# A change to a kernel

A Trainium2 kernel in raw Bass. Each change is traced through the code before it is run; then its result is given, and at the end why.

## The inputs

From the reference program:

~~~python
kernel_name = 'mk_recurrent_d1_jaxref_r4_57ef6a'
~~~

The reference program's inputs, by name, type and shape:

~~~text
L0_attn_x: float32 [4, 1024, 256]
L0_attn_Wq: float32 [256, 1024]
L0_attn_bq: float32 [1024]
L0_attn_Wkv: float32 [256, 256]
L0_attn_bkv: float32 [256]
L0_attn_Wo: float32 [1024, 256]
L0_ffn_router_w: float32 [256, 8]
L0_ffn_router_b: float32 [8]
L0_ffn_w1: float32 [8, 256, 1024]
L0_ffn_b1: float32 [8, 1024]
L0_ffn_w2: float32 [8, 1024, 256]
L0_ffn_b2: float32 [8, 256]
~~~

## The kernel

This version passes the check below. Parts that the changes do not touch are left out, as marked.

~~~python
from contextlib import ExitStack
import numpy as np
import concourse.bass as bass
from concourse import mybir
F32, F16, BF16, I32, U32 = (mybir.dt.float32, mybir.dt.float16, mybir.dt.bfloat16, mybir.dt.int32,
                            mybir.dt.uint32)
ALU, ACT, AX = mybir.AluOpType, mybir.ActivationFunctionType, mybir.AxisListType
ds = bass.ds
P = 128
WS = 64.0
EPS = 1e-5
MASKED = -3.0e38
FAR = -3.0e38
HEADS, HD = 8, 128
# ... lines 15 to 50 left out
def build(nc, x, wq, bq, wkv, bkv, wo, rw, rb, w1, b1, w2, b2, cst, pe, out):
    NB_, T, D = x.shape
    N = NB_ * T
    NT = N // P
    E, _, H = w1.shape
    DC, HT = D // P, H // P
# ... lines 57 to 59 left out
    UNITS = 2 * N // P + E - 1
    NBLK = UNITS - TWIN
    C_TH, C_BL = C_E + E, C_E + E + 2 * MOST
    C_FU = C_BL + UNITS
    C_LN, C_TK = C_FU + NBLK, C_FU + NBLK + P
    C_TRI = C_TK + NT
    TRI = (NT + 1) * E
    CW = C_TRI + NT * E // P * TRI
    SC = float(HD) ** -0.25
    SLOTS = UNITS * P
    W1, W2 = DC * H, HT * D
    WE = 2 * W1 + 2 * W2
    B_Q, B_K = E * HT, E * HT + HEADS
    PIECES = 8
# ... lines 74 to 77 left out
    xp_d = nc.dram_tensor("xn_split", (N, 2 * D), F16, kind="Internal").ap()
    xp_v = xp_d.rearrange("(n p) d -> p n d", p=P)
    rows_d = nc.dram_tensor("expert_rows", (SLOTS, 2 * D), F16, kind="Internal").ap()
    y_d = nc.dram_tensor("expert_outputs", (SLOTS, D), F32, kind="Internal").ap()
    y_v = y_d.rearrange("(k p) d -> p k d", p=P)
    xT_d = nc.dram_tensor("xn_turned", (NB_ - 1, P, QT * 2 * DC * P), F16, kind="Internal").ap()
    wo_d = nc.dram_tensor("wo_split", (P, 2, HEADS, D), F16, kind="Internal").ap()
    def tensors(ctx):
        def pb(name, shape, dt):
            return ctx.enter_context(nc.psum_tensor(name, shape, dt))
        def sem(name):
            return ctx.enter_context(nc.semaphore(name))
        return pb, sem
# ... lines 91 to 95 left out
    bias = kept.take("bias", [P, E * HT + HEADS + 2], F32)
    id16 = kept.take("id16", [P, P], F16)
# ... lines 98 to 100 left out
    wkv_p = kept.take("wkv_p", [P, 2, DC, 2 * HD], F16)
# ... lines 102 to 104 left out
    rowx = [moe.take(f"rowx{i}", [P, 2 * D], F16) for i in range(4)]
    bxT = [moe.take(f"bxT{i}", [P, 2, 2 * DC, P], F16) for i in range(3)]
    table_at = moe.at - 2 * 2 * 2 * DC * P * 2
    w_at = moe.at
    w_p = moe.take("w_p", [P, E * WE], F16)
    y = [moe.take(f"y{i}", [P, 2, D], F32) for i in range(3)]
    wo_b = moe.take("wo_b", [P, 2, 2, D], F16)
# ... lines 112 to 117 left out
    x_all = raw.take("a_x_all", [P, NT, D], F32)
# ... lines 119 to 122 left out
    xTb_next = top.take("xTb_next", [P, QT, 2 * DC, P], F16)
    wq_late = top.take("wq_late", [P, 2 * DC * HEADS * HD], F16)
# ... lines 125 to 136 left out
    ld = [whole.enter_context(nc.semaphore(f"rows_in{i}")) for i in range(3)]
    eu_ = whole.enter_context(nc.semaphore("e_up"))
# ... lines 139 to 162 left out
    def load(eng, n):
        if n >= 3:
            eng.wait_ge(eu_, 4 * (n - 3) + 4)
        for t, m in enumerate(places_of(n)):
# ... lines 167 to 170 left out
    def stage(eng, p):
# ... lines 172 to 178 left out
        elif p >= WO:
            eng.dma_start(pair, wo[(p - WO) * 2 * P:(p - WO + 1) * 2 * P, :].rearrange("(g p) d -> p g d", p=P)).then_inc(wl[p % 2], 16)
        elif p >= WQ:
            eng.dma_start(flat, wq[c * P:(c + 1) * P, g * 512:(g + 1) * 512]).then_inc(wl[p % 2], 16)
        elif part < 4:
# ... lines 184 to 186 left out
    def halves(p):
# ... lines 188 to 192 left out
        if p >= WQ:
            at = part // 2 * HEADS * HD + part % 2 * 512
            low = DC * HEADS * HD
            return wq_late[:, at:at + 512], wq_late[:, low + at:low + at + 512], 0
# ... lines 197 to 202 left out
    def split(eng, p):
# ... lines 204 to 210 left out
        eng.tensor_scalar(full, full, WS, 1.0, ALU.mult, ALU.mult).then_inc(ws_, 1)
# ... lines 212 to 214 left out
        eng.tensor_tensor(lo, full, hi, ALU.subtract).then_inc(wd_, 1)
# ... lines 216 to 218 left out
    def first_low(eng, q):
        hi, lo, _ = halves(q)
        eng.wait_ge(wh0_, q + 1)
        eng.scalar_tensor_tensor(lo, raw_of(q), WS, hi, ALU.mult, ALU.subtract).then_inc(wd_, 1)
# ... lines 223 to 231 left out
GROUP_OF = {u: (i, sum(w + 1 for w in g[:g.index(u)]) * P) for i, g in enumerate(GROUPS) for u in g}
TURNED_ORDER = (1, 3, 0, 2, 4)
GROUP_AT = {i: sum(2 * (u + 1) for g in TURNED_ORDER[:x] for u in GROUPS[g]) for x, i in enumerate(TURNED_ORDER)}
# ... lines 235 to 237 left out
class Jobs:
    def __init__(self, heads):
        self.at, self.order, self.bank = {}, [], []
        for k in range(5 * heads):
            n, i = k // 5, k % 5
            b = n // HEADS
            job, bank = None, "J"
            if n == 0:
                job, bank = (("V", 0, 0), ("V", 0, 1), ("Q", 2, 0), ("Q", 2, 1), None)[i], ("J", "O0", "O1", "J", "")[i]
            elif i in (0, 2) and n + 2 < heads:
                job = ("Q", n + 2, i // 2)
            elif i == 1 and n % HEADS >= 4 and HEADS * (b + 1) < heads:
                job, bank = ("KKVV"[n % HEADS - 4], b + 1, n % 2), "S"
            if job:
                self.at[k] = len(self.order)
                self.order.append(job)
                self.bank.append(bank)
    def issued(self, k):
        return sum(1 for s in self.at if s < k)
    def turned(self, q):
        return sum(1 for p in range(q + 1) if self.order[p][0] != "V")
    def freed(self, q):
        return max((p + 1 for p in range(q) if self.bank[p] == self.bank[q]), default=0)
    def count(self, kind, m):
        return self.order.index((kind, m, 1)) + 1
def routing(v, ctx, sem, psU):
    T, QT, D, DC, E, NT, NBLK, UNITS, MOST, TWIN = (v[k] for k in ("T", "QT", "D", "DC", "E", "NT", "NBLK", "UNITS", "MOST", "TWIN"))
    SC, HT, PIECES, CW, C_TH, C_BL, C_FU, C_LN, C_TK, C_TRI, TRI = (v[k] for k in ("SC", "HT", "PIECES", "CW", "C_TH", "C_BL", "C_FU", "C_LN", "C_TK", "C_TRI", "TRI"))
    pos, who, gate, blk_e, bias, id16, idb, maskb, pe_sb = (v[k] for k in (
        "pos", "who", "gate", "blk_e", "bias", "id16", "idb", "maskb", "pe_sb"))
    xf, xp_v, xT_d, xTb_next, xs_, wh0_, halves = (v[k] for k in ("xf", "xp_v", "xT_d", "xTb_next", "xs_", "wh0_", "halves"))
# ... lines 269 to 275 stand in the diff
    w_raw = v["w_raw"]
    def sb(name, shape, dt):
        return area.take("a_" + name, shape, dt)
    c_sb = sb("tables", [P, CW], F32)
    x_all = v["x_all"]
    xp = sb("xp", [P, NT, 2, D], F16)
    xT = sb("xT", [P, NT - QT, 2 * DC, P], F16)
    dead = Arena(v["nc"], v["x_at"])
    oh_r = dead.take("a_oh_r", [P, CHUNKS, P, PER], F16)
    assert dead.at <= v["x_at"] + NT * D * 2
    oh_q = sb("oh_q", [P, CHUNKS, UNITS, PER], F16)
    L, L2, slot = (sb(s, [P, NT, E], F32) for s in ("L", "L2", "slot"))
    both, oh = (sb(s, [P, 2, NT, E], F32) for s in ("both", "oh"))
    cand, oh0, oh1 = both[:, 0], oh[:, 0], oh[:, 1]
    tri16 = sb("tri16", [P, PARTS, TRI], F16)
    tot16 = sb("tot16", [P, PARTS * P], F16)
    over = Arena(v["nc"], v["table_at"])
    lane16 = over.take("a_lane16", [P, P, PER], F16)
    unit16 = over.take("a_unit16", [P, UNITS, PER], F16)
    assert over.at <= v["w_at"]
    ids16 = sb("ids16", [P, NT], F16)
    r16 = sb("r16", [P, COLS], F16)
    q16 = sb("q16", [P, COLS], F16)
    up16 = sb("up16", [P, P], F16)
    one16 = sb("one16", [P, P], F16)
    brow = sb("brow", [ROWS, P], F32)
    rbb = sb("rbb", [P, E], F32)
    eps = sb("eps", [P, 1], F32)
    rw_s = sb("rw_s", [P, DC, E], F32)
    rw_p = sb("rw_p", [P, 2, DC, E], F16)
    st = sb("st", [P, NT, 6], F32)
    mv = sb("mv", [P, NT, 2], F32)
    rs = sb("rs", [P, 4, NT], F32)
    M16 = sb("M16", [P, NT * E], F16)
    m_ = [sb(f"m{i}", [P, NT], F32) for i in range(2)]
    at_ = sb("at", [P, 2, NT], F32)
    ix = [at_[:, i] for i in range(2)]
    ex = sb("ex", [P, 3, NT], F32)
    se = [sb(f"scane{i}", [P, 2, E], F32) for i in range(2)]
    nbl = sb("nbl", [P, 2, E], F32)
    q_i = sb("q_i", [P, 2, NT], U32)
    cmpb = sb("cmpb", [P, max(NBLK, 2 * MOST) * E], F32)
    bf = sb("bf", [P, 2, NBLK], F32)
    ends, lim, move, last = (sb(s, [P, E], F32) for s in ("ends", "lim", "move", "last"))
    first = sb("first", [P, 1], F32)
    assert area.at <= v["top_at"]
    lanes, units, ids = c_sb[:, C_LN:C_LN + P], c_sb[:, C_BL:C_BL + UNITS], c_sb[:, C_TK:C_TK + NT]
    flat = [psU[i][:, :, :].rearrange("p a n -> p (a n)") for i in range(6)]
    turn_bank, psX, psJ = flat[:4], flat[4], flat[5]
    psL = psX[:, 0:NT * E]
# ... lines 326 to 331 stand in the diff
    (s_b, s_bz, s_rh, s_rl, s_lg, s_ch, s_pos, s_diff, s_pick, s_tot, s_t16, s_cnt, s_e, s_oh, s_sp) = map(sem, (
        "bias_turned", "bias_kept", "rw_hi", "rw_lo", "logits", "chain", "slots_known",
        "top_diff", "picked", "totals", "totals_kept", "counted", "exp_diff", "one_hot", "slots_placed"))
    def before(p, some):
        return sum(1 for i in range(p + 1) if i in some)
# ... lines 337 to 354 stand in the diff
                        at = (4 * t + 2 * h + c) * P
                        mm = eng.transpose(bank[:, at:at + P], xp[:, 2 * p + t, h, c * P:(c + 1) * P], id16[:, :])
# ... lines 357 to 364 stand in the diff
                    for c in range(DC):
                        mm = eng.matmul(psL[:, t * E:(t + 1) * E], turned(p)[:, i, 2 * a + c, :], rw_p[:, b, c, :],
                                        start=(k == 0), stop=(k == 3 * DC - 1))
                        k += 1
            if p == TWOS - 1:
                mm.then_inc(s_lg, 1)
        def counts():
            eng.wait_ge(s_one, 1)
            eng.wait_ge(s_pick, 1)
            for h in range(PARTS):
                mm = eng.matmul(psJ[:, h * P:(h + 1) * P], M16[:, h * P:(h + 1) * P], one16[:, :], start=True, stop=True)
            mm.then_inc(s_tot, 1)
            eng.wait_ge(s_tab, 4)
            eng.wait_ge(s_t16, 1)
            for h in range(PARTS):
                eng.matmul(psR, tot16[:, h * P:(h + 1) * P], tri16[:, h, :], start=(h == 0), stop=False)
            eng.matmul(psR[:, 0:NT * E], up16[:, :], M16[:, :], start=False, stop=True).then_inc(s_cnt, 1)
        def place(s):
            eng.wait_ge(s_oh, s + 1)
            for j in range(PER):
                mm = eng.matmul(psJ[:, 0:UNITS], oh_r[:, s, :, j], oh_q[:, s, :, j],
                                start=(s == 0 and j == 0), stop=(s == CHUNKS - 1 and j == PER - 1))
# ... lines 387 to 399 stand in the diff
        counts()
        for s in range(CHUNKS):
# ... lines 402 to 413 stand in the diff
        eng.dma_start(c_sb[:, 0:C_TRI], cst[:, 0:C_TRI]).then_inc(s_c, 16)
        for dst, src in ((rw_s[:, :, :], rw.rearrange("(c p) e -> p c e", p=P)),
                         (rbb[:, :], rb.partition_broadcast(P)),
                         (brow[0:E * HT, :], b1.rearrange("e (h p) -> (e h) p", p=P)),
                         (brow[E * HT:E * HT + HEADS, :], bq.rearrange("(h p) -> h p", p=P)),
                         (brow[E * HT + HEADS:, :], bkv.rearrange("(h p) -> h p", p=P))):
            eng.dma_start(dst, src).then_inc(s_br, 16)
        eng.dma_start(c_sb[:, C_TRI:], cst[:, C_TRI:]).then_inc(s_ct, 16)
        eng.wait_ge(s_z, 1)
        eng.activation(ex[:, 2, 0:1], eps[:, :], ACT.Sqrt)
        eng.wait_ge(s_c, 16)
        for dst, src in ((id16[:, :], c_sb[:, 0:P]), (idb[:, :], c_sb[:, 0:P]), (maskb[:, :], c_sb[:, P:2 * P]),
                         (up16[:, :], c_sb[:, 2 * P:3 * P])):
# ... lines 427 to 449 stand in the diff
                         (unit16[:, :, :], units.unsqueeze(2).to_broadcast([P, UNITS, PER])), (ids16[:, :], ids)):
            eng.activation(dst, src, ACT.Copy).then_inc(s_tab, 1)
        for q in range(PIECES):
            weights(q)
        eng.wait_ge(s_diff, 1)
        eng.activation(ex[:, 0, :], ex[:, 2, :], ACT.Exp).then_inc(s_e, 1)
        for q in range(PIECES, 2 * PIECES):
            weights(q)
        eng.dma_start(pe_sb[:, :], pe).then_inc(s_pe, 16)
        eng.wait_ge(s_pe, 16)
    def on_vector(eng):
        n_ch = [0]
        def step(ins):
            n_ch[0] += 1
            ins.then_inc(s_ch, 1)
        def link(ins):
            step(ins)
            eng.wait_ge(s_ch, n_ch[0])
        def stats(g):
            eng.wait_ge(s_x[g], 16)
            for n in range(4 * g, 4 * g + 4):
                eng.bn_stats(st[:, n, :], x_all[:, n, :]).then_inc(s_bn, 1)
        def variance(n1, sl):
            eng.wait_ge(s_bn, n1)
            step(eng.tensor_tensor(mv[:, sl, 0], st[:, sl, 1], st[:, sl, 4], ALU.add))
            step(eng.tensor_tensor(rs[:, 1, sl], st[:, sl, 1], st[:, sl, 4], ALU.subtract))
            link(eng.tensor_tensor(rs[:, 2, sl], st[:, sl, 2], st[:, sl, 5], ALU.add))
            step(eng.tensor_scalar(mv[:, sl, 0], mv[:, sl, 0], 0.5, None, ALU.mult))
            link(eng.tensor_tensor(rs[:, 1, sl], rs[:, 1, sl], rs[:, 1, sl], ALU.mult))
            link(eng.tensor_scalar(rs[:, 1, sl], rs[:, 1, sl], 0.25, None, ALU.mult))
            eng.scalar_tensor_tensor(mv[:, sl, 1], rs[:, 2, sl], 1.0 / D, rs[:, 1, sl], ALU.mult, ALU.add).then_inc(s_var, 1)
        def rstd(k, sl):
            eng.wait_ge(s_sd, k)
            step(eng.tensor_scalar(rs[:, 1, sl], mv[:, sl, 1], EPS, None, ALU.add))
            link(eng.reciprocal(rs[:, 2, sl], rs[:, 0, sl]))
            link(eng.tensor_tensor(rs[:, 3, sl], rs[:, 2, sl], rs[:, 2, sl], ALU.mult))
            link(eng.tensor_tensor(rs[:, 3, sl], rs[:, 3, sl], rs[:, 1, sl], ALU.mult))
            link(eng.tensor_scalar(rs[:, 3, sl], rs[:, 3, sl], -0.5, 1.5, ALU.mult, ALU.add))
            eng.tensor_tensor(rs[:, 0, sl], rs[:, 2, sl], rs[:, 3, sl], ALU.mult).then_inc(s_rs, 1)
            eng.wait_ge(s_rs, k)
        def normal(p):
            for t in (2 * p, 2 * p + 1):
                a = eng.tensor_scalar(x_all[:, t, :], x_all[:, t, :], mv[:, t, 0:1], rs[:, 0, t:t + 1], ALU.subtract, ALU.mult)
            a.then_inc(s_xn, 1)
        def low(p):
            sl = slice(2 * p, 2 * p + 2)
# ... lines 496 to 508 stand in the diff
        cnt = psR[:, NT * E:(NT + 1) * E]
        def choose(i):
            src, hot = ((L, oh0), (L2, oh1))[i]
            if i == 0:
                eng.wait_ge(s_lg, 1)
                link(eng.scalar_tensor_tensor(L[:, :, :], psL.rearrange("p (n e) -> p n e", e=E), 1.0 / WS,
                                              rbb[:, :].unsqueeze(1).to_broadcast([P, NT, E]), ALU.mult, ALU.add))
            link(eng.tensor_reduce(m_[i][:, :], src[:, :, :], AX.X, ALU.max))
            link(eng.tensor_tensor(cand[:, :, :], src[:, :, :], wide_e(m_[i][:, :]), ALU.is_lt))
            link(eng.scalar_tensor_tensor(cand[:, :, :], cand[:, :, :], float(E), numbers, ALU.mult, ALU.add))
            link(eng.tensor_reduce(ix[i][:, :], cand[:, :, :], AX.X, ALU.min))
            link(eng.tensor_tensor(hot[:, :, :], numbers, wide_e(ix[i][:, :]), ALU.is_equal))
            if i == 0:
                link(eng.scalar_tensor_tensor(L2[:, :, :], oh0[:, :, :], FAR, L[:, :, :], ALU.mult, ALU.add))
            else:
                eng.tensor_tensor(M16[:, :].rearrange("p (n e) -> p n e", e=E), oh0[:, :, :], oh1[:, :, :],
                                  ALU.add).then_inc(s_pick, 1)
                eng.tensor_tensor(ex[:, 2, :], m_[1][:, :], m_[0][:, :], ALU.subtract).then_inc(s_diff, 1)
        def gates():
            eng.wait_ge(s_e, 1)
            link(eng.tensor_scalar(ex[:, 1, :], ex[:, 0, :], 1.0, None, ALU.add))
            link(eng.reciprocal(gate[:, 0, :], ex[:, 1, :]))
            step(eng.tensor_tensor(gate[:, 1, :], ex[:, 0, :], gate[:, 0, :], ALU.mult))
        def blocks():
            cm = cmpb[:, 0:2 * MOST * E].rearrange("p (j e k) -> p j e k", j=2, e=E)
            eng.wait_ge(s_cnt, 1)
            for j in range(2):
                link(eng.tensor_tensor(cm[:, j], c_sb[:, C_TH + j * MOST:C_TH + (j + 1) * MOST].unsqueeze(1).to_broadcast([P, E, MOST]),
                                       cnt.unsqueeze(2).to_broadcast([P, E, MOST]), ALU.is_lt))
            link(eng.tensor_reduce(nbl[:, :, :], cm, AX.X, ALU.add))
            link(eng.tensor_tensor(nbl[:, 0, :], nbl[:, 0, :], nbl[:, 1, :], ALU.subtract))
# ... lines 540 to 543 left out
            step(eng.tensor_scalar(first[:, :], se[1][:, 1, E - 1:E], 2.0, 2.0 * TWIN, ALU.mult, ALU.max))
            step(eng.tensor_scalar(ends[:, :], se[1][:, 1, :], 2.0, None, ALU.mult))
            step(eng.tensor_scalar(lim[:, :], nbl[:, 1, :], float(BLK), None, ALU.mult))
            link(eng.tensor_tensor(se[0][:, :, :], se[1][:, :, :], nbl[:, :, :], ALU.subtract))
            link(eng.scalar_tensor_tensor(move[:, :], se[0][:, 0, :], first[:, :], ends[:, :], ALU.add, ALU.subtract))
        def ranks():
# ... lines 550 to 552 left out
            step(eng.scalar_tensor_tensor(slot[:, :, :], row(se[0][:, 1, :]), float(BLK), rank, ALU.mult, ALU.add))
            link(eng.tensor_tensor(cand[:, :, :], rank, row(lim[:, :]), ALU.is_ge))
            link(eng.tensor_tensor(cand[:, :, :], cand[:, :, :], row(move[:, :]), ALU.mult))
            link(eng.scalar_tensor_tensor(slot[:, :, :], cand[:, :, :], float(P), slot[:, :, :], ALU.mult, ALU.add))
        def slots():
            link(eng.tensor_tensor(both[:, :, :, :], oh[:, :, :, :], slot[:, :, :].unsqueeze(1).to_broadcast([P, 2, NT, E]), ALU.mult))
            link(eng.tensor_reduce(at_[:, :, :], both[:, :, :, :], AX.X, ALU.add))
            link(eng.tensor_copy(pos[:, :, :], at_[:, :, :]))
            link(eng.tensor_scalar(q_i[:, :, :], pos[:, :, :], 7, None, ALU.logical_shift_right))
            link(eng.tensor_copy(q16[:, :], q_i[:, :, :].rearrange("p i n -> p (i n)")))
            eng.scalar_tensor_tensor(r16[:, :], q16[:, :], -float(P), at_[:, :, :].rearrange("p i n -> p (i n)"),
                                     ALU.mult, ALU.add).then_inc(s_pos, 1)
            eng.wait_ge(s_pos, 1)
        def owners():
            cb = cmpb[:, 0:NBLK * E].rearrange("p (k e) -> p k e", e=E)
            ones = NBLK - TWIN
            step(eng.tensor_scalar(last[:, :], se[1][:, 0, :], first[:, :], None, ALU.add))
            link(eng.tensor_tensor(cb, c_sb[:, C_FU:C_FU + NBLK].unsqueeze(2).to_broadcast([P, NBLK, E]),
                                   ends[:, :].unsqueeze(1).to_broadcast([P, NBLK, E]), ALU.is_ge))
            link(eng.tensor_reduce(bf[:, 0, :], cb, AX.X, ALU.add))
            link(eng.tensor_tensor(cb[:, 0:ones], c_sb[:, C_FU + TWIN:C_FU + NBLK].unsqueeze(2).to_broadcast([P, ones, E]),
                                   last[:, :].unsqueeze(1).to_broadcast([P, ones, E]), ALU.is_ge))
            step(eng.tensor_reduce(bf[:, 1, TWIN:], cb[:, 0:ones], AX.X, ALU.add))
            link(eng.scalar_tensor_tensor(bf[:, 0, :], bf[:, 0, :], float(E), bf[:, 0, :], ALU.is_lt, ALU.mult))
            link(eng.tensor_tensor(bf[:, 0, TWIN:], bf[:, 0, TWIN:], bf[:, 1, TWIN:], ALU.add))
            eng.tensor_scalar(blk_e[:, :], bf[:, 0, :], float(E - 1), None, ALU.min).then_inc(v["own_"], 1)
        def one_hots(s):
            at = slice(s * PER, (s + 1) * PER)
            step(eng.tensor_tensor(oh_r[:, s], lane16[:, :, :], r16[:, at].unsqueeze(1).to_broadcast([P, P, PER]), ALU.is_equal))
            link(eng.tensor_tensor(oh_q[:, s], unit16[:, :, :], q16[:, at].unsqueeze(1).to_broadcast([P, UNITS, PER]),
                                   ALU.is_equal))
            c = s * PER % NT
            eng.tensor_tensor(oh_q[:, s], oh_q[:, s], ids16[:, c:c + PER].unsqueeze(1).to_broadcast([P, UNITS, PER]),
                              ALU.mult).then_inc(s_oh, 1)
        for g in range(4):
            stats(g)
# ... lines 589 to 613 stand in the diff
        eng.tensor_copy(tot16[:, :], psJ[:, 0:PARTS * P]).then_inc(s_t16, 1)
        gates()
        blocks()
        ranks()
        slots()
        eng.wait_ge(s_tab, 4)
        for s in range(CHUNKS):
            one_hots(s)
        eng.wait_ge(s_sp, 1)
        eng.tensor_scalar(who[:, :], psJ[:, 0:UNITS], float(T * 2), None, ALU.add).then_inc(v["who_"], 1)
        owners()
        for q in range(PIECES):
            v["first_low"](eng, q)
# ... lines 627 to 632 stand in the diff
            v["gather"](eng, n)
    def on_sync(eng):
        for g in range(LOADS):
            eng.dma_start(x_all[:, 4 * g:4 * g + 4, :], xf[:, 4 * g:4 * g + 4, :]).then_inc(s_x[g], 16)
        eng.wait_ge(s_x[5], 16)
# ... lines 638 to 643 stand in the diff
        low_done(eng, TWOS - 1)
        eng.dma_start(w_raw[1][:, 0:4, :].rearrange("p (c g) n -> p c (g n)", c=DC), w1[1].rearrange("(c p) n -> p c n", p=P)).then_inc(s_w[2], 16)
        eng.dma_start(w_raw[1][:, 4:8, :].rearrange("p q (g d) -> p (q g) d", d=D), w2[1].rearrange("(g p) d -> p g d", p=P)).then_inc(s_w[3], 16)
# ... lines 647 to 652 stand in the diff
            eng.dma_start(xT_d[b], xT[:, b * QT:(b + 1) * QT].rearrange("p t h n -> p (t h n)")).then_inc(v["xk_"], 16)
        for n in range(2):
            v["straight"](eng, n)
    return on_tensor, on_scalar, on_vector, on_gpsimd, on_sync
def experts(v, ctx, sem, psU, psY):
    D, DC, E, HT, H, W1, W2, WE, NBLK, UNITS = (v[k] for k in ("D", "DC", "E", "HT", "H", "W1", "W2", "WE", "NBLK", "UNITS"))
    blk_e, bias, w_p, bxT, b2, y_v, ld, up_ = (v[k] for k in ("blk_e", "bias", "w_p", "bxT", "b2", "y_v", "ld", "eu_"))
    st_, TWIN = v["st_"], v["TWIN"]
    units_of, loaded = v["units_of"], v["loaded"]
    FIRST = v["FIRST"]
    wd_, PIECES, AHEAD, QT, y_o, y = (v[k] for k in ("wd_", "PIECES", "AHEAD", "QT", "y_o", "y"))
    R, U, PAIR = 2 * P, 6, HT // 2
    area = Arena(v["nc"], v["moe_at"])
    sb = area.take
    b2b = sb("b2b", [P, E * D], F32)
    h32 = [sb(f"h32_{i}", [P, 2, R], F32) for i in range(4)]
    hp = [sb(f"hp{i}", [P, 2, HT, R], F16) for i in range(2)]
    assert area.at <= v["top_at"]
    b_l = sem("b2_in")
    (rl_, hh_, hl_, dn_, yb_) = map(sem, ("e_relu", "e_hi", "e_lo", "e_down", "e_rows"))
    def expert(eng, n):
        b = v["ORDER"][n]
        return eng.value_load(blk_e[0:1, b:b + 1], min_val=0, max_val=E - 1)
    def on_sync(eng):
        for n in range(2, 4):
            v["straight"](eng, n)
        for n in range(4, AHEAD):
            v["keep"](eng, n)
# ... lines 681 to 693 left out
    def on_tensor(eng):
# ... lines 695 to 706 left out
        def down(n, t, g, k):
            a, b = PASSES[k]
            mm = eng.matmul(psY[n % 2][:, t, :], hp[n % 2][:, a, g, t * P:(t + 1) * P],
                            weight(n, 2 * W1 + (2 * g + b) * D, D),
                            start=(g == 0 and k == 0), stop=(g == HT - 1 and k == 2))
            if t == len(units_of(n)) - 1 and g == HT - 1 and k == 2:
# ... lines 713 to 720 left out
        for n in range(NBLK + 1):
# ... lines 722 to 733 left out
            for g in range(HT):
# ... lines 735 to 742 left out
                for k in range(3 * DC):
# ... lines 744 to 747 left out
                    elif n and k % 2:
# ... lines 749 to 752 left out
    def on_scalar(eng):
# ... lines 754 to 758 left out
        for n in range(NBLK):
            e = expert(eng, n)
            rows = len(units_of(n)) * P
            for q in range(PAIR):
# ... lines 763 to 766 left out
                for g in range(2):
                    a = eng.activation(h32[w % 4][:, g, 0:rows], psU[w % U][:, g, 0:rows], ACT.Relu,
                                       bias=bias[:, ds(e * HT + 2 * q + g, 1)], scale=1.0 / WS)
# ... lines 770 to 778 left out
    def on_vector(eng):
        def split(n, q):
# ... lines 781 to 784 left out
            sl, rows = slice(2 * q, 2 * q + 2), slice(0, len(units_of(n)) * P)
            full, hi, lo = h32[w % 4][:, :, rows], hp[n % 2][:, 0, sl, rows], hp[n % 2][:, 1, sl, rows]
            eng.tensor_copy(hi, full).then_inc(hh_, 1)
            eng.wait_ge(hh_, w + 1)
            eng.tensor_tensor(lo, full, hi, ALU.subtract).then_inc(hl_, 1)
        def rows(n):
# ... lines 791 to 797 left out
            eng.scalar_tensor_tensor(y[n % 3][:, 0:tiles, :], psY[n % 2][:, 0:tiles, :], 1.0 / WS,
                                     b2b[:, ds(e * D, D)].unsqueeze(1).to_broadcast([P, tiles, D]),
                                     ALU.mult, ALU.add).then_inc(yb_, 1)
# ... lines 801 to 822 left out
def front(nc, v):
    with ExitStack() as ctx:
        def sem(name):
            return ctx.enter_context(nc.semaphore(name))
        psU = [ctx.enter_context(nc.psum_tensor(f"psU{i}", [P, 2, 2 * P], F32)) for i in range(6)]
        psY = [ctx.enter_context(nc.psum_tensor(f"psY{i}", [P, 2, 2 * P], F32)) for i in range(2)]
        route, expert = routing(v, ctx, sem, psU), experts(v, ctx, sem, psU, psY)
# ... lines 830 to 850 left out
def attention(nc, v):
    T, QT, D, DC, E, NT, NBLK, UNITS = (v[k] for k in ("T", "QT", "D", "DC", "E", "NT", "NBLK", "UNITS"))
    SC, HT, B_Q, B_K, W1, W2, WE, PIECES = (v[k] for k in ("SC", "HT", "B_Q", "B_K", "W1", "W2", "WE", "PIECES"))
    pos, gate, bias, idb, maskb, pe_sb = (v[k] for k in ("pos", "gate", "bias", "idb", "maskb", "pe_sb"))
# ... lines 855 to 861 left out
    turn_of = {c: s for s, c in enumerate(seq)}
    with ExitStack() as ctx:
# ... lines 864 to 866 left out
        def sem(name):
            return ctx.enter_context(nc.semaphore("b_" + name))
# ... lines 869 to 871 left out
        kp = [sb(f"kp{i}", [P, 2, T], F16) for i in range(2)]
        vp = [sb(f"vp{i}", [P, 2, QT, HD], F16) for i in range(2)]
        xr = [sb(f"x_row{i}", [P, D], F32) for i in range(3)]
        xTb = [v["xTb_next"], sb("xTb_other", [P, QT, 2 * DC, P], F16)]
        wo_p = sb("wo", [P, 2, HEADS, D], F16)
        q_at = area.at
        Q = [sb(f"Q{i}", [P, 2, T], F16) for i in range(3)]
        ph = [sb(f"ph{i}", [P, 2 * T], F16) for i in range(4)]
# ... lines 880 to 883 left out
        outs = [sb(f"outs{i}", [P, 2, HEADS, T], F16) for i in range(2)]
        pT = sb("pT", [P, QT * (QT + 1), P], F16)
# ... lines 886 to 894 left out
        psJ = pb("psJ", [P, 512], F32)
        row_bank = [psS[0][:, 0, :], psS[0][:, 1, :], psS[1][:, 0, :], psS[1][:, 1, :]]
        pre_bank = [psS[1][:, 0, :], psS[1][:, 1, :], psS[2][:, 0, :], psJ[:, :], psO[0][:, :], psO[1][:, :]]
        job_bank = {"J": psJ[:, :], "O0": psO[0][:, :], "O1": psO[1][:, :], "S": psS[2][:, 0, :]}
        (pm_, pt_, pa_, pl_, sc_, mx_, ex_, rc_, ha_, lo_, pv_, ah_, al_, jm_, jp_, jh_, jl_, om_, ob_, of_) = map(sem, (
            "pre_matmul", "pre_unscaled", "pre_hi", "pre_lo", "scores", "maxima", "exponentials", "reciprocals", "p_hi", "p_lo",
            "values", "o_hi", "o_lo", "job_matmul", "job_pe", "job_hi", "job_lo", "o_rows", "bank_rows", "bank_out"))
        tp = [sem(f"turned{i}") for i in range(4)]
        xl = [sem(f"xT_in{i}") for i in range(2)]
        yl = [sem(f"y_in{i}") for i in range(3)]
        xq = [sem(f"x_in{i}") for i in range(3)]
        xo = [sem(f"x_out{i}") for i in range(3)]
        u0_, f_, th_, G_, ot_, oa_, xf_, fo_, fl_, wol = map(sem, (
# ... lines 908 to 916 left out
        def _(eng):
# ... lines 918 to 924 left out
            def project(kind, m, j, bank):
# ... lines 926 to 929 left out
                if kind == "V":
                    for t in range(4):
                        mm = proj(bank[:, t * P:(t + 1) * P], lambda a, c: xb[:, 4 * j + t, 2 * a + c, :],
# ... lines 933 to 936 left out
                return proj(bank.rearrange("p (t n) -> p t n", n=P), w, lambda a, c: xb[:, 4 * j:4 * j + 4, 2 * a + c, :])
            def scores(n, i):
# ... lines 939 to 949 left out
                if i == 4 and k - 3 in jobs.at and jobs.bank[jobs.at[k - 3]] == "S":
                    eng.wait_ge(jl_, jobs.at[k - 3] + 1)
                kb = kp[n // HEADS % many]
                for u in GROUPS[i]:
                    o = GROUP_OF[u][1]
                    w_all = (u + 1) * P
                    for lo in range(0, w_all, 512):
# ... lines 957 to 959 left out
                        for kk, (a, c) in enumerate(PASSES):
# ... lines 961 to 965 left out
            def values(n, s):
# ... lines 967 to 977 left out
                for j in range(u + 1):
                    for kk, (a, c) in enumerate(PASSES):
# ... lines 980 to 982 left out
                for kk, (a, c) in enumerate(PASSES):
# ... lines 984 to 986 left out
            def o_tile(c):
# ... lines 988 to 993 left out
                for h in range(HEADS):
                    for kk, (a, e) in enumerate(PASSES):
                        mm = eng.matmul(psJ[:, 0:D], outs[b % many][:, a, h, t * P:(t + 1) * P], wo_p[:, e, h, :],
                                        start=(h == 0 and kk == 0), stop=(h == HEADS - 1 and kk == 2))
                mm.then_inc(om_, 1)
            def rows_out(j, h0, h1):
                ob = outs[(NH // HEADS - 1) % many]
                for i in (2 * j, 2 * j + 1):
                    dst = row_bank[j][:, (i % 2) * D:(i % 2 + 1) * D]
                    for h in range(h0, h1):
                        for kk, (a, e) in enumerate(PASSES):
# ... lines 1005 to 1009 left out
            for c, (kind, m, j) in enumerate((("K", 0, 0), ("K", 0, 1), ("Q", 0, 0), ("Q", 0, 1), ("Q", 1, 0), ("Q", 1, 1))):
                project(kind, m, j, pre_bank[c]).then_inc(pm_, 1)
            for n in range(NH):
                for i in range(5):
# ... lines 1014 to 1017 left out
                    if k in jobs.at:
# ... lines 1019 to 1021 left out
                        if jobs.bank[q] == "S":
                            eng.wait_ge(ex_, 5 * n)
                        if n == 0:
                            eng.wait_ge(pl_, {"J": 4, "O0": 5, "O1": 6}[jobs.bank[q]])
                        if i == 0 and n >= HEADS + 2:
                            eng.wait_ge(ot_, n - HEADS - 1)
                        project(*jobs.order[q], job_bank[jobs.bank[q]]).then_inc(jm_, 1)
# ... lines 1029 to 1052 left out
        def _(eng):
            def expo(k):
# ... lines 1055 to 1057 left out
                for x, u in enumerate(GROUPS[k % 5]):
                    i, o, w = wide(u)
                    at = 2 * (k % 4) + x
                    a = eng.activation(pr[k % 3][:, o:o + w], psS[BUF[i]][:, :, :].rearrange("p a n -> p (a n)")[:, o:o + w], ACT.Exp,
                                       bias=nmax[:, at:at + 1], accum_out=rsum[:, at:at + 1])
                a.then_inc(ex_, 1)
            def o_high(n, half):
# ... lines 1065 to 1067 left out
                eng.activation(o_half(n, half, 0), o_bank[half], ACT.Identity, bias=bias[:, B_V:B_V + 1]).then_inc(ah_, 1)
            def job_high(q):
                kind, m, j = jobs.order[q]
                bank = job_bank[jobs.bank[q]]
                if kind == "V":
                    eng.wait_ge(jm_, q + 1)
                    eng.activation(vp[m % many][:, 0, 4 * j:4 * j + 4, :], bank.rearrange("p (t n) -> p t n", n=P),
                                   ACT.Copy, scale=1.0 / WS).then_inc(jh_, 1)
                else:
                    dst, col = (kp[m % many], B_K) if kind == "K" else (Q[m % 3], B_Q + m % HEADS)
                    eng.wait_ge(jp_, jobs.turned(q))
                    eng.activation(dst[:, 0, j * 512:(j + 1) * 512], bank, ACT.Identity,
                                   bias=bias[:, col:col + 1]).then_inc(jh_, 1)
            def high(k):
                eng.wait_ge(rc_, k + 1)
                if k >= 4:
                    eng.wait_ge(tp[k % 4], landed(k - 4))
                for x, u in enumerate(GROUPS[k % 5]):
                    _, o, w = wide(u)
                    at = 2 * (k % 4) + x
                    a = eng.activation(ph[k % 4][:, 2 * o:2 * o + w], pr[k % 3][:, o:o + w], ACT.Copy, scale=rrec[:, at:at + 1])
                a.then_inc(ha_, 1)
            def weigh(c):
# ... lines 1091 to 1094 left out
                eng.activation(fb[s % 2][:, :], yg[s % 3][:, 0, :], ACT.Copy, scale=gate[:, 0, c:c + 1]).then_inc(u0_, 1)
# ... lines 1096 to 1100 left out
            def tanh(c):
                s = turn_of[c]
                eng.wait_ge(f_, s + 1)
                eng.activation(thb[s % 2][:, :], fb[s % 2][:, :], ACT.Tanh, scale=0.5).then_inc(th_, 1)
            for c, (kind, m, j) in enumerate((("K", 0, 0), ("K", 0, 1), ("Q", 0, 0), ("Q", 0, 1), ("Q", 1, 0), ("Q", 1, 1))):
                eng.wait_ge(pt_, c + 1)
                dst, col = (kp[0], B_K) if kind == "K" else (Q[m], B_Q + m)
                eng.activation(dst[:, 0, j * 512:(j + 1) * 512], pre_bank[c], ACT.Identity,
                               bias=bias[:, col:col + 1]).then_inc(pa_, 1)
            for k in range(LAST + 2):
# ... lines 1111 to 1113 left out
                if 1 <= k <= LAST:
                    high(k - 1)
# ... lines 1116 to 1131 left out
        def _(eng):
            def unscale(c, j):
                eng.wait_ge(pm_, c + 1)
                eng.scalar_tensor_tensor(pre_bank[c], pre_bank[c], SC / WS, pe_sb[:, j * 512:(j + 1) * 512],
                                         ALU.mult, ALU.add).then_inc(pt_, 1)
            def pre_low(c, dst, col, j):
                eng.wait_ge(pa_, c + 1)
                eng.scalar_tensor_tensor(dst[:, 1, j * 512:(j + 1) * 512], pre_bank[c], bias[:, col:col + 1],
                                         dst[:, 0, j * 512:(j + 1) * 512], ALU.add, ALU.subtract).then_inc(pl_, 1)
            def maxima(k):
                eng.wait_ge(sc_, k + 1)
                for x, u in enumerate(GROUPS[k % 5]):
# ... lines 1144 to 1148 left out
            def job_positions(q):
                kind, m, j = jobs.order[q]
                if kind != "V":
                    bank = job_bank[jobs.bank[q]]
                    eng.wait_ge(jm_, q + 1)
                    eng.scalar_tensor_tensor(bank, bank, SC / WS, pe_sb[:, j * 512:(j + 1) * 512],
                                             ALU.mult, ALU.add).then_inc(jp_, 1)
            def job_low(q):
                kind, m, j = jobs.order[q]
                bank = job_bank[jobs.bank[q]]
                eng.wait_ge(jh_, q + 1)
                if kind == "V":
                    sl = slice(4 * j, 4 * j + 4)
                    eng.scalar_tensor_tensor(vp[m % many][:, 1, sl, :], bank.rearrange("p (t n) -> p t n", n=P), 1.0 / WS,
                                             vp[m % many][:, 0, sl, :], ALU.mult, ALU.subtract).then_inc(jl_, 1)
                else:
                    dst, col = (kp[m % many], B_K) if kind == "K" else (Q[m % 3], B_Q + m % HEADS)
                    sl = slice(j * 512, (j + 1) * 512)
                    eng.scalar_tensor_tensor(dst[:, 1, sl], bank, bias[:, col:col + 1], dst[:, 0, sl],
                                             ALU.add, ALU.subtract).then_inc(jl_, 1)
            def reciprocals(k):
                eng.wait_ge(ex_, k + 1)
                at = slice(2 * (k % 4), 2 * (k % 4) + len(GROUPS[k % 5]))
                eng.reciprocal(rrec[:, at], rsum[:, at]).then_inc(rc_, 1)
            def low(k):
                eng.wait_ge(ha_, k + 1)
                for x, u in enumerate(GROUPS[k % 5]):
                    _, o, w = wide(u)
                    at = 2 * (k % 4) + x
                    a = eng.scalar_tensor_tensor(ph[k % 4][:, 2 * o + w:2 * o + 2 * w], pr[k % 3][:, o:o + w], rrec[:, at:at + 1],
                                                 ph[k % 4][:, 2 * o:2 * o + w], ALU.mult, ALU.subtract)
                a.then_inc(lo_, 1)
            def o_low(n, half):
                eng.wait_ge(ah_, 2 * n + half + 1)
                eng.scalar_tensor_tensor(o_half(n, half, 1), o_bank[half], bias[:, B_V:B_V + 1], o_half(n, half, 0),
                                         ALU.add, ALU.subtract).then_inc(al_, 1)
            def whole_f(c):
                s = turn_of[c]
                eng.wait_ge(u0_, s + 1)
                eng.scalar_tensor_tensor(fb[s % 2][:, :], yg[s % 3][:, 1, :], gate[:, 1, c:c + 1], fb[s % 2][:, :],
                                         ALU.mult, ALU.add).then_inc(f_, 1)
            def gated(c):
# ... lines 1191 to 1195 left out
                eng.scalar_tensor_tensor(dst, thb[s % 2][:, :], 1.0, fb[s % 2][:, :], ALU.add, ALU.mult).then_inc(G_, 1)
            def o_gated(c):
# ... lines 1198 to 1200 left out
                eng.scalar_tensor_tensor(g, psJ[:, 0:D], 0.5 / WS, g, ALU.mult, ALU.mult).then_inc(ot_, 1)
# ... lines 1202 to 1207 left out
            for k in range(LAST + 2):
# ... lines 1209 to 1221 left out
                if k >= 2:
                    low(k - 2)
# ... lines 1224 to 1228 left out
            def closing(s):
# ... lines 1230 to 1232 left out
                eng.scalar_tensor_tensor(g, row_bank[j], 0.5 / WS, g, ALU.mult, ALU.mult).then_inc(of_, 1)
# ... lines 1234 to 1247 left out
        def _(eng):
# ... lines 1249 to 1259 left out
            for i, o in enumerate(v["y_o"]):
# ... lines 1261 to 1275 left out
        def _(eng):
            def turn(k):
                i, n = k % 5, k // 5
                eng.wait_ge(lo_, k + 1)
                if n:
                    eng.wait_ge(pv_, 4 * (n - 1) + (1, 2, 3, 4, 4)[i])
                at, blocks = GROUP_AT[i], sum(2 * (u + 1) for u in GROUPS[i])
                eng.dma_start_transpose(pT[:, at:at + blocks, :], ph[k % 4][:, 0:blocks * P]).then_inc(tp[k % 4], 16)
# ... lines 1284 to 1292 left out
            for i, o in enumerate(v["y_o"]):
                eng.wait_ge(o, 16 * len(range(i, NBLK, 3)))
            for k in range(LAST + 2):
                n, i = k // 5, k % 5
                if k >= 2:
                    turn(k - 2)
# ... lines 1299 to 1318 left out
def kernel(**inputs):
# ... lines 1320 to 1328 left out
    shape = tuple(inputs["L0_attn_x"].shape)
# ... lines 1330 to 1335 left out
~~~

## The check

Each version is built for the chip and then run in the instruction-level simulator with its race detector on. The run must end, and the outputs must be finite and agree with the reference within bounds. A version can fail by a data race, a semaphore race, a deadlock, NaN or inf, wrong values, a read of memory that it has not written, or a refusal by the build. The simulator fills memory that was never written with NaN and refuses most reads of bytes that still belong to an earlier tile.

## Change 1, to the kernel above

~~~diff
--- before.py
+++ after.py
@@ -269,7 +269,9 @@
     bq, bkv, rw, rb, w1, b1, w2, cst, pe = (v[k] for k in ("bq", "bkv", "rw", "rb", "w1", "b1", "w2", "cst", "pe"))
     COLS, PER, HALF = 2 * NT, 8, NT // 2
     CHUNKS, TWOS, LOADS = COLS // PER, NT // 2, 8
-    OUT_DVE = (TWOS - 3, TWOS - 1)
+    BY_DMA = tuple(range(0, TWOS - 2, 2))
+    BY_PE = tuple(p for p in range(TWOS) if p not in BY_DMA)
+    OUT_DVE = (TWOS - 2,)
     PARTS = NT * E // P
     ROWS = E * HT + HEADS + 2
     area = Arena(v["nc"], v["raw_end"])
@@ -326,6 +328,8 @@
     psR = psX[:, 0:(NT + 1) * E]
     s_x = [sem(f"x_loaded{i}") for i in range(LOADS)]
     s_w = [sem(f"w_in{i}") for i in range(4)]
+    s_dt = [sem(f"turned_by_dma{i}") for i in range(4)]
+    s_xp = sem("xn_by_pool")
     (s_c, s_ct, s_br, s_pe, s_z, s_one, s_bn, s_var, s_sd, s_rs, s_xn, s_xh, s_ld, s_t, s_ea, s_ed, s_cc, s_tab) = map(sem, (
         "tables_in", "prefix_table_in", "biases_in", "positions_in", "zeroed", "ones", "stats", "variance", "std", "rstd",
         "xn", "xn_hi", "xn_lo", "turned", "out_by_act", "out_by_dve", "casts", "tables_cast"))
@@ -337,18 +341,21 @@
     def turned(p):
         return xTb_next[:, 2 * p:2 * p + 2] if p < QT // 2 else xT[:, 2 * p - QT:2 * p - QT + 2]
     def out_done(eng, p):
-        if p in OUT_DVE:
+        if p in BY_DMA:
+            eng.wait_ge(s_dt[p // 2 % 4], 16 * (p // 8 + 1))
+        elif p in OUT_DVE:
             eng.wait_ge(s_ed, before(p, OUT_DVE))
         else:
-            eng.wait_ge(s_ea, p + 1 - before(p, OUT_DVE))
+            eng.wait_ge(s_ea, before(p, BY_PE) - before(p, OUT_DVE))
     def low_done(eng, p):
         eng.wait_ge(s_ld, p + 1)
     def on_tensor(eng):
-        def turn(p):
+        def turn(e):
+            p = BY_PE[e]
             low_done(eng, p)
-            if p >= 4:
-                out_done(eng, p - 4)
-            bank = turn_bank[p % 4].bitcast(F16)
+            if e >= 4:
+                out_done(eng, BY_PE[e - 4])
+            bank = turn_bank[e % 4].bitcast(F16)
             for t in range(2):
                 for h in range(2):
                     for c in range(DC):
@@ -357,8 +364,6 @@
             mm.then_inc(s_t, 1)
         def logits(p):
             out_done(eng, p)
-            if p == 0:
-                eng.wait_ge(s_rl, 1)
             for i in range(2):
                 t, k = 2 * p + i, 0
                 for a, b in PASSES:
@@ -387,13 +392,17 @@
             if s == CHUNKS - 1:
                 mm.then_inc(s_sp, 1)
         eng.wait_ge(s_cc, 4)
-        for p in range(TWOS):
-            turn(p)
-            if p == 3:
+        eng.wait_ge(s_rl, 1)
+        for e in range(len(BY_PE)):
+            turn(e)
+            if e == 1:
                 eng.wait_ge(s_br, 80)
                 eng.transpose(psJ[:, 0:ROWS], brow[:, :], c_sb[0:ROWS, 0:ROWS]).then_inc(s_b, 1)
-            if p >= 2:
-                logits(p - 2)
+            if 1 <= e <= 7:
+                logits(BY_PE[e - 1])
+            if e >= 2 and e - 2 < len(BY_DMA) - 1:
+                logits(BY_DMA[e - 2])
+        logits(BY_DMA[-1])
         logits(TWOS - 2)
         logits(TWOS - 1)
         eng.wait_ge(s_bz, 3)
@@ -402,12 +411,19 @@
             place(s)
     def on_scalar(eng):
         def high(p):
-            eng.wait_ge(s_xn, p + 1)
+            if p < TWOS // 2:
+                eng.wait_ge(s_xp, p + 1)
+            else:
+                eng.wait_ge(s_xn, p - TWOS // 2 + 1)
             sl = slice(2 * p, 2 * p + 2)
             eng.activation(xp[:, sl, 0, :], x_all[:, sl, :], ACT.Copy).then_inc(s_xh, 1)
         def out(p):
-            eng.wait_ge(s_t, p + 1)
-            eng.activation(turned(p).rearrange("p t h n -> p (t h n)"), turn_bank[p % 4].bitcast(F16), ACT.Copy).then_inc(s_ea, 1)
+            eng.wait_ge(s_t, BY_PE.index(p) + 1)
+            eng.activation(turned(p).rearrange("p t h n -> p (t h n)"), turn_bank[BY_PE.index(p) % 4].bitcast(F16), ACT.Copy).then_inc(s_ea, 1)
+        def root(k):
+            sl = slice(k * HALF, (k + 1) * HALF)
+            eng.wait_ge(s_var, k + 1)
+            eng.activation(rs[:, 0, sl], mv[:, sl, 1], ACT.Sqrt, bias=eps[:, :]).then_inc(s_sd, 1)
         def weights(q):
             eng.wait_ge(s_w[q // 4], 16)
             eng.activation(halves(q)[0], v["raw_of"](q), ACT.Copy, scale=WS).then_inc(wh0_, 1)
@@ -427,23 +443,22 @@
             eng.activation(dst, src, ACT.Copy).then_inc(s_cc, 1)
         eng.wait_ge(s_br, 80)
         eng.activation(rw_p[:, 0], rw_s[:, :, :], ACT.Copy, scale=WS).then_inc(s_rh, 1)
-        for k in range(2):
-            sl = slice(k * HALF, (k + 1) * HALF)
-            for p in range(k * TWOS // 2, (k + 1) * TWOS // 2):
-                if p == k * TWOS // 2:
-                    eng.wait_ge(s_var, k + 1)
-                    eng.activation(rs[:, 0, sl], mv[:, sl, 1], ACT.Sqrt, bias=eps[:, :]).then_inc(s_sd, 1)
-                high(p)
-                if p >= 2 and p - 2 not in OUT_DVE:
-                    out(p - 2)
-                if p == 7:
-                    eng.wait_ge(s_b, 1)
-                    eng.activation(bias[:, 0:E * HT], psJ[:, 0:E * HT], ACT.Copy).then_inc(s_bz, 1)
-                    eng.activation(bias[:, E * HT:ROWS - 1], psJ[:, E * HT:ROWS - 1], ACT.Copy, scale=SC).then_inc(s_bz, 1)
-                    eng.activation(bias[:, ROWS - 1:], psJ[:, ROWS - 1:ROWS], ACT.Copy).then_inc(s_bz, 1)
-        for p in (TWOS - 2, TWOS - 1):
-            if p not in OUT_DVE:
-                out(p)
+        behind = {7: 1, 8: 3, 9: 5, 11: 7, 13: 9, 15: 11}
+        root(0)
+        for p in range(6):
+            high(p)
+        root(1)
+        for p in range(6, TWOS):
+            high(p)
+            if p in behind:
+                out(behind[p])
+            if p == 9:
+                eng.wait_ge(s_b, 1)
+                eng.activation(bias[:, 0:E * HT], psJ[:, 0:E * HT], ACT.Copy).then_inc(s_bz, 1)
+                eng.activation(bias[:, E * HT:ROWS - 1], psJ[:, E * HT:ROWS - 1], ACT.Copy, scale=SC).then_inc(s_bz, 1)
+                eng.activation(bias[:, ROWS - 1:], psJ[:, ROWS - 1:ROWS], ACT.Copy).then_inc(s_bz, 1)
+        out(TWOS - 3)
+        out(TWOS - 1)
         eng.wait_ge(s_ct, 16)
         for dst, src in ((tri16[:, :, :], c_sb[:, C_TRI:].rearrange("p (h t) -> p h t", t=TRI)),
                          (lane16[:, :, :], lanes.unsqueeze(2).to_broadcast([P, P, PER])),
@@ -496,13 +511,8 @@
             eng.wait_ge(s_xh, p + 1)
             eng.tensor_tensor(xp[:, sl, 1, :], x_all[:, sl, :], xp[:, sl, 0, :], ALU.subtract).then_inc(s_ld, 1)
         def out(p):
-            eng.wait_ge(s_t, p + 1)
-            eng.tensor_copy(turned(p).rearrange("p t h n -> p (t h n)"), turn_bank[p % 4].bitcast(F16)).then_inc(s_ed, 1)
-        def after(p):
-            if 0 <= p - 1 < TWOS:
-                low(p - 1)
-            if p - 3 in OUT_DVE:
-                out(p - 3)
+            eng.wait_ge(s_t, BY_PE.index(p) + 1)
+            eng.tensor_copy(turned(p).rearrange("p t h n -> p (t h n)"), turn_bank[BY_PE.index(p) % 4].bitcast(F16)).then_inc(s_ed, 1)
         def wide_e(a):
             return a.unsqueeze(2).to_broadcast([P, NT, E])
         numbers = c_sb[:, 3 * P:3 * P + E].unsqueeze(1).to_broadcast([P, NT, E])
@@ -589,25 +599,20 @@
         variance(HALF, slice(0, HALF))
         stats(4)
         rstd(1, slice(0, HALF))
-        for p in range(4):
-            normal(p)
-            after(p)
         for g in (5, 6, 7):
             stats(g)
-            if g == 5:
-                eng.wait_ge(s_rh, 1)
-                eng.scalar_tensor_tensor(rw_p[:, 1], rw_s[:, :, :], WS, rw_p[:, 0], ALU.mult, ALU.subtract).then_inc(s_rl, 1)
-            normal(g - 1)
-            after(g - 1)
         variance(NT, slice(HALF, NT))
-        normal(7)
-        after(7)
+        eng.wait_ge(s_rh, 1)
+        eng.scalar_tensor_tensor(rw_p[:, 1], rw_s[:, :, :], WS, rw_p[:, 0], ALU.mult, ALU.subtract).then_inc(s_rl, 1)
+        for p in range(4):
+            low(p)
         rstd(2, slice(HALF, NT))
         for p in range(8, TWOS):
             normal(p)
-            after(p)
-        for p in range(TWOS, TWOS + 3):
-            after(p)
+            low(p - 4)
+        for p in range(TWOS - 4, TWOS):
+            low(p)
+        out(TWOS - 2)
         choose(0)
         choose(1)
         eng.wait_ge(s_tot, 1)
@@ -627,6 +632,11 @@
     def on_gpsimd(eng):
         eng.memset(eps[:, :], EPS).then_inc(s_z, 1)
         eng.memset(one16[:, :], 1.0).then_inc(s_one, 1)
+        eng.wait_ge(s_rs, 1)
+        for p in range(TWOS // 2):
+            for t in (2 * p, 2 * p + 1):
+                a = eng.tensor_scalar(x_all[:, t, :], x_all[:, t, :], mv[:, t, 0:1], rs[:, 0, t:t + 1], ALU.subtract, ALU.mult)
+            a.then_inc(s_xp, 1)
         eng.wait_ge(xs_, 64)
         eng.wait_ge(v["who_"], 1)
         for n in range(4):
@@ -638,6 +648,12 @@
         eng.dma_start(w_raw[0][:, 0:4, :].rearrange("p (c g) n -> p c (g n)", c=DC), w1[0].rearrange("(c p) n -> p c n", p=P)).then_inc(s_w[0], 16)
         eng.wait_ge(s_x[7], 16)
         eng.dma_start(w_raw[0][:, 4:8, :].rearrange("p q (g d) -> p (q g) d", d=D), w2[0].rearrange("(g p) d -> p g d", p=P)).then_inc(s_w[1], 16)
+        for d, p in enumerate(BY_DMA):
+            low_done(eng, p)
+            if d >= 4:
+                eng.wait_ge(s_dt[d % 4], 16 * (d // 4))
+            eng.dma_start_transpose(turned(p).rearrange("p t h n -> p (t h) n"),
+                                    xp[:, 2 * p:2 * p + 2].rearrange("p t h d -> p (t h d)")).then_inc(s_dt[d % 4], 16)
         for g in range(4):
             low_done(eng, 4 * g + 3)
             eng.dma_start(xp_v[:, g * QT:(g + 1) * QT, :], xp[:, g * QT:(g + 1) * QT].rearrange("p n h d -> p n (h d)")).then_inc(xs_, 16)
@@ -647,6 +663,7 @@
         for p in range(v["FIRST"], v["FIRST"] + 2):
             v["stage"](eng, p)
         for b in range(3):
+            out_done(eng, 4 * b + 4)
             out_done(eng, 4 * b + 5)
             out_done(eng, 4 * b + 6)
             out_done(eng, 4 * b + 7)
~~~

### Trace

1. Hunks in order.
- Names: BY_DMA, BY_PE and OUT_DVE, where OUT_DVE becomes `(TWOS - 2,)`.
- New semaphores `s_dt[0..3]` and `s_xp`.
- `out_done` gains a DMA branch and a new `s_ea` count. `turn(e)` takes its bank as `e % 4`. The `s_rl` wait leaves `logits` and moves ahead of the loop. The order of turns and logits changes.
- ACT: `high` waits on `s_xp` or `s_xn`; `root(k)` is new; the `out` calls go by `behind`.
- DVE: `after` is gone; normals 0-7 leave it; order of stats, `rw_p[:, 1]`, `low` and `out(14)` changes.
- Pool: normals 0-7 on `x_all[:, 0:16]`.
- Sync: seven `dma_start_transpose` from `xp` into `turned(p)`, plus an extra `out_done(4b+4)` before `xT_d`.

2. Constants. Eight loads of four tiles give NT=32, so TWOS=16. Turns with `(4*t+2*h+c)*P` and 2*DC=4 give DC=2, D=256. The `xT_d` loop over 3 batches gives QT=8. BY_DMA = 0,2,4,6,8,10,12; BY_PE = 1,3,5,7,9,11,13,14,15; OUT_DVE = (14,).

3. Do the counts in `out_done` match the increments? ACT issues out(1),3,5,7,9,11 by `behind`, then `out(TWOS - 3)` = 13 and out(15). For p=1 the wait is 1, for p=9 it is 5, for p=13 it is 7, and for p=15 it is 9-1=8. These are exactly the positions in ACT's order. For p=14, `s_ed` needs 1. For DMA, p=0 is d=0, `s_dt[0]` at 16; p=8 is d=4, `s_dt[0]` at 32; p=12 is d=6, `s_dt[2]` at 32. All agree.

4. Can a DMA wait be met by another DMA's partial increments? The Trainium skill's DMA page warns that two DMAs in flight on one semaphore make partial counts ambiguous. `if d >= 4: eng.wait_ge(s_dt[d % 4], 16 * (d // 4))` makes d=4 wait for d=0's full 16 first, and likewise d=5 and d=6. One DMA per semaphore is in flight at a time.

5. Transpose shape and contents. The source `xp[:, 2p:2p+2]` is [128, 1024] fp16, contiguous per partition. The destination is [128, 8, 128]. Block 4t+2h+c holds columns c*128.. of half h of tile t, which is the index PE used, `at = (4 * t + 2 * h + c) * P`, and what `logits` reads as `2 * a + c`. The attention call has the same form, `pT[:, at:at + blocks, :]` from `ph`. Two-byte dtype, SBUF destination, 128 partitions, sync queue: legal by the skill's X-bar constraints. Destination slices step by 2 KiB per tile pair.

6. Could two transposing streams overlap, the silent corruption on that page? All seven are on the sync queue, one stream. Pool's gathers begin only after `eng.wait_ge(v["who_"], 1)`; `who_` follows `s_lg`, and PE reaches `s_lg` after `out_done` on every BY_DMA entry. The bodies of `gather` and `straight` are left out, but `straight` is issued later on sync, after waits on p=4..12. Attention's transposes come later.

7. Pool normals: new reader and writer of `x_all`, new reader of `mv` and `rs`. `eng.wait_ge(s_rs, 1)` follows rstd(1). DVE before that waited `s_x[0..3]`, and `eng.wait_ge(s_bn, n1)` with n1=16, so the loads have landed and bn_stats has finished reading tiles 0-15. `mv[:, sl, 0]`'s last write is a `step` covered by the next `link`. `rs[:, 0, sl]` is the instruction that increments `s_rs`. Meanwhile DVE and ACT write only 16:32 of `mv` and `rs`, and stats reads tiles 16-31. Disjoint.

8. Pool legality and completion. `tensor_scalar` has fp32 SBUF operands and [P,1] scalars, with no PSUM. Only the second of each pair increments `s_xp`. The skill has each Q7 core work through its own 16 partitions in order, and completion needs all eight cores, so the second's completion covers the first. The two tiles share no bytes. `high(p)` waits `s_xp >= p+1` for p<8, and DVE's `low` waits `s_xh`, so Pool's write reaches DVE through ACT.

9. `s_xn` now has 8 increments, from normal(8..15). ACT waits p-8+1: 1 for p=8, 8 for p=15. Consistent. `s_ld` still rises in order: low(0..3), low(4..11) inside the loop, low(12..15).

10. Deadlock trace, start. ACT root(0) needs `s_var` 1, which DVE gives with no dependence on ACT. rstd(1) takes `s_sd` 1, and Pool starts. ACT highs 0-5 follow Pool; root(1) needs `s_var` 2, and DVE reaches it through stats 5-7 alone. DVE then waits `s_rh`, which ACT issued before root(0), and low(0..3) need `s_xh` 1-4. PE's `s_rl` comes just before those. rstd(2) needs `s_sd` 2, given after high(5).

11. Middle. ACT p=7 does out(1): `s_t` 1 needs `s_ld` 2, done. p=8: normal(8) follows rstd(2); out(3) needs `s_ld` 4. p=9: normal(9) follows low(4); out(5) needs `s_t` 3, hence low(5), which follows normal(9) and needs only `s_xh` 6. PE before that runs the `brow` transpose and logits(1), both ready, so `s_b` is given before ACT's wait at p=9. p=11: out(7) needs low(7), after normal(11); PE beforehand needs logits(3), with `s_ea` 2 from p=8, and logits(0), the first DMA. p=13: out(9) needs low(9), after normal(13). PE's logits(5) and logits(2) are ready.

12. End. p=15: out(11) needs low(11), after normal(15), with `s_xh` 12 given. PE's logits(7) and logits(4) use `s_ea` 4 and d=2. Then out(13) needs turn e=6, preceded by logits(9) and logits(6). e=7 waits out(7) for bank 3; e=8 waits out(9) for bank 0. DVE's out(14) needs `s_t` 8 and comes after low(15), whose `s_xh` 16 precedes ACT's out(11). No cycle appears. Sync's transposes delay on `s_ld` up to 13 and, from d=4, on `s_dt`, and its first weight loads are already issued.

13. Is every logits tile run once? e=1..7 give 1,3,5,7,9,11,13; e=2..7 give 0,2,4,6,8,10; then 12, 14, 15. `p == TWOS - 1` is last, so `s_lg` is valid. Each column group opens with start and closes before the next opens, so cleared bits harm no unfinished group.

14. PSUM banks. e=4 to 8 wait for out of e-4. DVE out(14) reads bank 7%4=3 while PE and ACT use bank 0. `psJ` is reread by ACT only after `s_b`, and `counts` waits `s_bz` 3.

15. Aliases. `oh_r` over `x_all`: Pool's writes precede ACT's highs, which precede the lows on DVE. `w_raw[1]` waits `low_done(15)`. The `xT_d` copy for b covers p=4b+4..4b+7, and all four now have waits. xp's store for g waits low 4g+3.

16. Weighing. The riskiest new access is the sync transpose writing `turned(p)` against PE's reads, closed by `out_done` with `s_dt`; Pool's in-place normals are closed by `s_rs`, `s_bn` and `s_xp`. Semaphore totals are not printed, though five more is small. No fault was found, so a pass is forecast.

Verdict before the run: it passes the check (chance of passing: 88 in 100).

### Result

The version passed the check. It also gave the right result on a Trainium2 chip.

## Why change 1 passed

A near version deadlocked:

~~~text
DeadlockException: Deadlock detected!
simulate(): machine quiescent with 64 timeline(s) still parked — deadlock:
  core 0 I-16653: parked on SemWait { wait: SyncWait { sync_type: semaphore, id: 156, ant_name: Some("turned"), wait_mode: sem_ge_imm, wait_value: Some(4), wait_reg: None }, receive_overhead_ns: 8 }
  core 0 I-176: parked on SemWait { wait: SyncWait { sync_type: semaphore, id: 157, ant_name: Some("out_by_act"), wait_mode: sem_ge_imm, wait_value: Some(2), wait_reg: None }, receive_overhead_ns: 29 }
[cut]
~~~

From that version to this one:

~~~diff
--- before.py
+++ after.py
@@ -419,5 +419,5 @@
             eng.activation(xp[:, sl, 0, :], x_all[:, sl, :], ACT.Copy).then_inc(s_xh, 1)
         def out(p):
-            eng.wait_ge(s_t, p + 1)
+            eng.wait_ge(s_t, BY_PE.index(p) + 1)
             eng.activation(turned(p).rearrange("p t h n -> p (t h n)"), turn_bank[BY_PE.index(p) % 4].bitcast(F16), ACT.Copy).then_inc(s_ea, 1)
         def root(k):
@@ -512,5 +512,5 @@
             eng.tensor_tensor(xp[:, sl, 1, :], x_all[:, sl, :], xp[:, sl, 0, :], ALU.subtract).then_inc(s_ld, 1)
         def out(p):
-            eng.wait_ge(s_t, p + 1)
+            eng.wait_ge(s_t, BY_PE.index(p) + 1)
             eng.tensor_copy(turned(p).rearrange("p t h n -> p (t h n)"), turn_bank[BY_PE.index(p) % 4].bitcast(F16)).then_inc(s_ed, 1)
         def wide_e(a):
~~~

The easiest place to break was a change of numbering. `turn(e)` runs nine turns over BY_PE = 1, 3, 5, 7, 9, 11, 13, 14, 15, and each adds one to `s_t`. So `s_t` counts positions in BY_PE, while `out(p)` is still called with the pair number. `eng.wait_ge(s_t, BY_PE.index(p) + 1)` converts between them.

The near version kept `eng.wait_ge(s_t, p + 1)`. Its `out(1)` waited for 2, which the turn of pair 3 supplies. `out(3)` waited for 4, the turn of pair 7. After its third turn (e=2, pair 5), PE runs `logits(3)`, and `out_done` there waits `s_ea` >= 2, which only `out(3)` supplies. `s_t` stays at 3, so each waits on the other. The message shows exactly these: "turned" at 4 and "out_by_act" at 2. This version's `out(3)` waits for 2, already given by e=1.

The DVE copy had the same fault: `out(14)` would have waited for 15 when only nine increments exist (not reached in that run). The rule comes from the code: a wait must count what its semaphore counts. The message confirms it.

The trace in hindsight. The forecast was right. Steps 10 to 12 decided it: they use `s_t` 1, 3 and 8 for `out(1)`, `out(5)` and `out(14)`, and the recount agrees; `out(3)` needs 2, as its `s_ld` 4 implies. One slip: step 14 says of `out(14)` "while PE and ACT use bank 0", but ACT's `out(13)`, which can overlap it, reads bank 6 % 4 = 2, and PE's logits write `psX`. No bank is shared, so the conclusion stands. Step 6 rested on left-out `gather` and `straight` bodies, and step 16 noted the unprinted semaphore total; the build and the simulator pass settle the total for this version, and the right result on the chip shows only that no corruption appeared in that run.

To carry over. When a change makes a loop run over a subset, so that a semaphore counts positions and no longer item numbers, recompute every wait on it with real values, and check that no wait's target depends on the waiter's own later step.
